# A change to a kernel

A Trainium2 kernel in raw Bass. Each change is traced through the code before it is run; then its result is given, and at the end why.

## The inputs

From the reference program:

~~~python
kernel_name = 'mk_gnn_preln_d2_gnn_r8_99bfd8'
~~~

The reference program's inputs, by name, type and shape:

~~~text
x: float32 [6250, 256]
src: int32 [100000]
dst: int32 [100000]
edge_attr_128: float32 [100000, 128]
node_vec1: float32 [6250, 1]
node_vec1_n2: float32 [6250, 1]
L0_gnn_w_in: float32 [256, 256]
L0_gnn_b_in: float32 [256]
L0_gnn_ln1_g: float32 [2, 256]
L0_gnn_ln1_b: float32 [2, 256]
L0_gnn_ln2_g: float32 [2, 256]
L0_gnn_ln2_b: float32 [2, 256]
L0_gnn_wq: float32 [2, 256, 256]
L0_gnn_bq: float32 [2, 256]
L0_gnn_wk: float32 [2, 256, 256]
L0_gnn_bk: float32 [2, 256]
L0_gnn_wv: float32 [2, 256, 256]
L0_gnn_bv: float32 [2, 256]
L0_gnn_wo: float32 [2, 256, 256]
L0_gnn_bo: float32 [2, 256]
L0_gnn_w1: float32 [2, 256, 1024]
L0_gnn_b1: float32 [2, 1024]
L0_gnn_w2: float32 [2, 1024, 256]
L0_gnn_b2: float32 [2, 256]
L1_gnn_z_in: float32 [512, 256]
L1_gnn_z_out: float32 [512, 256]
L1_gnn_W_cent: float32 [1, 256]
L1_gnn_b_cent: float32 [256]
L1_gnn_W_vor: float32 [1, 256]
L1_gnn_b_vor: float32 [256]
L1_gnn_W_sum: float32 [128, 256]
L1_gnn_b_sum: float32 [256]
~~~

## The kernel

This version passes the check below. Parts that the changes do not touch are left out, as marked.

~~~python
import concourse.bass as bass
from concourse import mybir
from contextlib import ExitStack
f32 = mybir.dt.float32
bf16 = mybir.dt.bfloat16
i32 = mybir.dt.int32
ALU = mybir.AluOpType
ACT = mybir.ActivationFunctionType
AX = mybir.AxisListType
P = 128
N = 6250
E = 100000
D = 256
H = 8
DH = D // H
# ... lines 16 to 19 left out
SCALE = float(DH) ** -0.5
# ... lines 21 to 27 left out
PAIRS = NT // 2
PT = ET // 2
GB = 8
UB = 2 * GB
NB = 56
NG = NB * GB
NI = NB * UB
# ... lines 35 to 40 stand in the diff
EG = 8
GROUPS = L * NT
YW = ED + 4
TABLES = 4
PE_AT = GB - 1
DVE_AT = 5
DUMMY = NP - P
SENTINEL = 1 << 20
assert NG >= PT + -(-N // P) - 1 and ET % 2 == 0 and NB % 2 == 0 and UB * H == P and NI % P == 0
assert GROUPS * EG * P >= E and DUMMY >= N
class Names:
# ... lines 52 to 55 left out
    def many(self, n):
        return [self.pool.pop(0) for _ in range(n)]
def gnn_kernel(nc, x, src_tiles, dst_tiles, src_rows, src_cols, edge_attr, vor_v, cent_v,
               w_in, b_in, ln1_g, ln1_b, ln2_g, ln2_b, wq, bq, wk, bk, wv, bv, wo, bo,
               w1, b1, w2, b2, z_in, z_out, w_cent, b_cent, w_vor, b_vor, w_sum, b_sum, out):
    Hd = nc.dram_tensor("h_scratch", [NPA, D], f32).ap()
    KVd = nc.dram_tensor("kv_scratch", [NPA, 2 * D], f32).ap()
    drel_d = nc.dram_tensor("drel_scratch", [NI * P], f32).ap()
    key_t = nc.dram_tensor("key_scratch", [NI * P + 2], f32)
    key_d = key_t.ap()
# ... lines 66 to 72 stand in the diff
    pool = [ctx.enter_context(nc.semaphore(f"sem{n}")) for n in range(96)]
    rows_in = ctx.enter_context(nc.semaphore("rows_in"))
    ring_in = [ctx.enter_context(nc.semaphore(f"ring_in{n}")) for n in range(2 * GB)]
    sc_s = [[ctx.enter_context(nc.semaphore(f"scatter{k}_{r}")) for r in range(TABLES)] for k in range(2)]
    zi_s = [ctx.enter_context(nc.semaphore(f"z_in{k}")) for k in range(2)]
    phase = [0]
    def sb(where, name, shape, dt=f32):
        return where.enter_context(nc.sbuf_tensor(f"{name}_{phase[0]}", shape, dt))
    def pb(where, name):
        return where.enter_context(nc.psum_tensor(f"{name}_{phase[0]}", [P, 512], f32))
    def end_phase():
        nc.gpsimd.sem_clear(range(pool[0].num, pool[-1].num + 1))
        nc.all_engine_barrier()
        phase[0] += 1
# ... lines 87 to 94 stand in the diff
        sums = sb(ctx, "sums", [P, NT * XW])
        with ExitStack() as ph:
            last_i = sb(ph, "last_i", [1, PT], i32)
            last_h = sb(ph, "last_h", [1, PT], i32)
            last_f = sb(ph, "last_f", [1, PT])
            tile_no = sb(ph, "tile_no", [1, PT])
# ... lines 101 to 129 left out
            with nc.Block() as block:
                @block.sync
                def _(sp):
# ... lines 133 to 155 left out
                    for at in (0, NI * P + 1):
                        sp.dma_start(key_d[at:at + 1].rearrange("(a n) -> a n", a=1), guard[:, :]).then_inc(stored, 16)
# ... lines 158 to 164 left out
                def _(g):
                    g.memset(ident[:, :], 0.0).then_inc(sel_base, 1)
# ... lines 167 to 190 left out
                def _(v):
# ... lines 192 to 207 left out
                    v.scalar_tensor_tensor(out=which[:, :], in0=group[:, :], scalar=-2.0, in1=unit_no[:, :],
                                           op0=ALU.mult, op1=ALU.add).then_inc(grp, 1)
# ... lines 210 to 220 left out
                    v.scalar_tensor_tensor(out=et[:, :], in0=pt[:, :], scalar=2.0, in1=which[:, :],
                                           op0=ALU.mult, op1=ALU.add).then_inc(grp, 1)
                    v.wait_ge(grp, 4)
                    v.tensor_copy(et_i[:, :], et[:, :]).then_inc(tables, 1)
                    v.tensor_tensor(out=nt[:, :], in0=group[:, :], in1=pt[:, :],
                                    op=ALU.subtract).then_inc(dve_c, 1)
                    v.wait_ge(dve_c, 4 + IC)
                    v.tensor_scalar(out=base[:, :], in0=nt[:, :], scalar1=float(P), scalar2=None,
                                    op0=ALU.mult).then_inc(dve_c, 1)
# ... lines 230 to 242 left out
                    v.scalar_tensor_tensor(out=valid[:, :, :], in0=drel[:, :, :], scalar=float(P),
                                           in1=ge0[:, :, :], op0=ALU.is_lt, op1=ALU.mult).then_inc(dve_c, 1)
                    v.wait_ge(dve_c, 7 + IC)
                    v.scalar_tensor_tensor(out=key[:, :, :], in0=drow[:, :, :], scalar=1.0,
                                           in1=valid[:, :, :], op0=ALU.add, op1=ALU.mult).then_inc(key_done, 1)
                    for c in range(IC):
                        v.wait_ge(tr_done, c + 1)
                        cols = slice(c * P, (c + 1) * P)
                        v.tensor_scalar(out=ndrel_t[:, cols], in0=(tr0, tr1)[c % 2][:, 0:P], scalar1=-1.0,
                                        scalar2=None, op0=ALU.mult)
                        v.tensor_copy(src_t[:, cols], (tr0, tr1)[c % 2][:, P:2 * P]).then_inc(tr_out, 1)
                @block.tensor
                def _(pe):
# ... lines 256 to 260 left out
                    for c in range(IC):
                        if c >= 2:
                            pe.wait_ge(tr_out, c - 1)
                        bank = (tr0, tr1)[c % 2]
                        pe.transpose(bank[:, 0:P], drel[:, c, :], ident[:, :])
                        pe.transpose(bank[:, P:2 * P], srow_f[:, c, :], ident[:, :]).then_inc(tr_done, 1)
# ... lines 267 to 274 stand in the diff
            goes_on = sb(ph, "goes_on", [NB, 1])
            chain = sb(ph, "chain", [NB, CW])
# ... lines 277 to 283 stand in the diff
                    for h in range(H):
                        sp.dma_start(win[h * UB:(h + 1) * UB, :, :],
                                     bass.AP(key_t, 0, [[P, UB], [UB * P, NB], [1, P + 2]])).then_inc(keys_in, 16)
                    sp.dma_start(first_key[:, :], bass.AP(key_t, 0, [[UB * P, NB], [1, 2]])).then_inc(first_in, 16)
                    sp.dma_start(first_drel[:, :], drel_d.rearrange("(b j) -> b j", b=NB)[:, 0:1],
                                 allow_slow_non_contiguous=True).then_inc(first_in, 16)
                    sp.wait_ge(zr, 1)
                    for r in range(TABLES):
                        for q in range(5):
# ... lines 293 to 299 stand in the diff
                @block.vector
# ... lines 301 to 313 stand in the diff
                    v.wait_ge(row_s, 1)
                    v.tensor_scalar(out=chain[:, 2 * P:CW], in0=iota_f[0:NB, :], scalar1=first_drel[:, 0:1],
                                    scalar2=goes_on[:, 0:1], op0=ALU.is_equal, op1=ALU.mult)
                    v.wait_ge(trn, 1)
                    v.tensor_scalar(out=chain[:, 0:2 * P], in0=cp[0:NB, 0:2 * P], scalar1=-BIG, scalar2=None,
                                    op0=ALU.mult).then_inc(ch_s, 1)
                    v.wait_ge(ch_s, 1)
                    v.memset(chain[:, 0:P:UB], -BIG)
                    v.memset(chain[:, P + UB - 1:2 * P:UB], -BIG).then_inc(ch_s, 1)
                @block.tensor
                def _(pe):
                    pe.wait_ge(red, 1)
                    pe.transpose(cp[0:NB, 0:P], has[:, 0, :], ident[:, :])
                    pe.transpose(cp[0:NB, P:2 * P], has[:, 1, :], ident[:, :]).then_inc(trn, 1)
            end_phase()
        def rows(d, n):
            return d[bass.ds(n * P, P), :]
        def project(l, queries=None):
            first = l < 0
            W = D if first else 3 * D
            src = x if first else Hd
            with ExitStack() as ph:
                w = sb(ph, "w", [P, 2, W])
                bias = sb(ph, "bias", [P, W])
# ... lines 338 to 355 left out
                with nc.Block() as block:
                    @block.sync
                    def _(sp):
                        if first:
                            sp.dma_start(w[:, :, :], w_in.rearrange("(c p) n -> p c n", p=P)).then_inc(w_in_s, 16)
                            sp.dma_start(bias[:, :], b_in.rearrange("(a n) -> a n", a=1).to_broadcast([P, D])).then_inc(w_in_s, 16)
                        else:
                            for j, (m, b) in enumerate(((wq, bq), (wk, bk), (wv, bv))):
                                cols = slice(j * D, (j + 1) * D)
                                sp.dma_start(w[:, :, cols], m[l].rearrange("(c p) n -> p c n", p=P)).then_inc(w_in_s, 16)
                                sp.dma_start(bias[:, cols], b[l:l + 1, :].to_broadcast([P, D])).then_inc(w_in_s, 16)
# ... lines 367 to 383 left out
                    def _(a):
                        def turned(t, k):
                            a.wait_ge(tr_s[k], t + 1)
                            a.wait_ge(mm_s[k], t)
                            a.activation(xT[:, k, :], tp[k][:, 0:D], ACT.Relu if first else ACT.Copy).then_inc(xt_s[k], 1)
# ... lines 389 to 400 left out
                    def _(g):
# ... lines 402 to 409 left out
                        g.tensor_tensor(out=rs[:, 0, :], in0=veps[:, 0, :], in1=neghalf[:, :], op=ALU.pow).then_inc(rs_s[0], 1)
                    @block.vector
                    def _(v):
                        if not first:
# ... lines 414 to 429 left out
                            v.tensor_scalar(out=bias[:, 0:D], in0=bias[:, 0:D], scalar1=SCALE, scalar2=None,
                                            op0=ALU.mult).then_inc(bias_ok, 1)
# ... lines 432 to 443 left out
                        def norm(t, k):
                            v.wait_ge(rs_s[k], t + 1)
                            v.wait_ge(tr_s[k], t)
                            v.tensor_scalar(out=xn[:, k, :], in0=hin[:, k, :], scalar1=mv[:, k, 0:1],
                                            scalar2=rs[:, k, :], op0=ALU.subtract, op1=ALU.mult).then_inc(xn_s[k], 1)
                        def results(t, k):
# ... lines 450 to 460 left out
                            at = (t * 2 + k) * QW
                            v.tensor_tensor(out=qk[:, k, :], in0=res[:, k, 0:D], in1=res[:, k, D:2 * D],
                                            op=ALU.mult).then_inc(pr_s[k], 1)
                            v.tensor_copy(queries[:, bass.ds(at, D)], res[:, k, 0:D])
                            v.wait_ge(pr_s[k], t + 1)
                            v.tensor_reduce(out=queries[:, bass.ds(at + D, H)],
                                            in_=qk[:, k, :].rearrange("p (h d) -> p h d", d=DH),
                                            axis=AX.X, op=ALU.add).then_inc(rd_s[k], 1)
# ... lines 469 to 521 left out
                skip_runtime_bounds_check_because="the table is clamped to NT - 1 and counts from 0")[1]
        def attend(l, queries):
            done = l * 32 * (NB // 2)
            LAST_N = NB + 1
            with ExitStack() as ph:
                kv = sb(ph, "kv", [P, 2 * UB, 2 * D])
# ... lines 528 to 534 stand in the diff
                hot_s = sb(ph, "hot_s", [P, 2, 4, P])
# ... lines 536 to 556 stand in the diff
                sum_p = [pb(ph, f"sum_p{j}") for j in range(2)]
                turned = pb(ph, "turned")
                small = pb(ph, "small")
# ... lines 560 to 571 stand in the diff
                        eng.wait_ge(sem, v)
                def periods(eng, period, first, last):
                    for n in range(first, 2):
                        period(n, n % 2, n // 2)
                    with eng.Fori(1, NB // 2 - 1) as t:
                        for b in range(2):
                            period(t * 2 + b, b, t)
                    for n in range(NB - 2, last + 1):
                        period(n, n % 2, n // 2)
                def message(n, g):
                    back, j = (2, g + 4) if g < 4 else (1, g - 4)
                    if isinstance(n, int) and not 0 <= n - back < NB:
                        return None
                    return back, j
                def has_scores(n):
                    return not isinstance(n, int) or n < NB
                def has_chain(n):
                    return not isinstance(n, int) or 1 <= n <= NB
                with nc.Block() as block:
                    @block.sync
                    def _(sp):
                        def load_src(n, par):
                            a = src_d[:, bass.ds(n * UB, UB)]
                            wait(sp, prod_s, n * GB - GB)
                            sp.dma_start(src_u[:, par, :], a).then_inc(src_in[par], 16)
                        def load_drow(n, f):
                            a = drel_d[bass.ds((n * UB + f * GB) * P, GB * P)].rearrange("(a n) -> a n", a=1).to_broadcast([P, GB * P])
                            wait(sp, far_q_s, n * 4 - 4 + 2 * f + 2)
                            sp.dma_start(drow[:, f, :], a).then_inc(drow_in[f], 16)
                        def period(n, par, t):
                            nxt = not isinstance(n, int) or n + 1 < NB
                            if nxt:
                                load_src(n + 1, 1 - par)
                                load_drow(n + 1, 0)
                            a = ndrel_d[:, bass.ds(n * UB, UB)]
                            wait(sp, far_s_s, n * 4 - 4)
# ... lines 608 to 624 stand in the diff
                    def _(g):
                        g.iota(unit_i[:, 0:1], [[0, 1]], base=0, channel_multiplier=1).then_inc(consts, 1)
                        def period(n, par, t):
                            g.wait_ge(src_in[par], t * 16 + 16)
                            for j in range(GB):
                                wait(g, msg_s, n * GB - 2 * GB + j + 1)
                                g.sem_inc(pool_go, 1)
                                for u in (2 * j, 2 * j + 1):
                                    slot = par * UB + u
                                    g.indirect_dma_start(
                                        out=kv[:, slot, :], out_offset=None, in_=KVd,
                                        in_offset=bass.IndirectOffsetOnAxis(ap=src_u[:, par, u:u + 1], axis=0)
                                    ).then_inc(ring_in[par * GB + j], 16)
                        periods(g, period, 0, NB - 1)
                        for pair in range(2 * GB):
                            g.wait_ge(ring_in[pair], done + 32 * (NB // 2))
                    @block.scalar
                    def _(a):
# ... lines 643 to 649 stand in the diff
                            f, c = q // 2, n * 4 + q
                            a.wait_ge(drow_in[f], n * 16 + 16)
                            wait(a, hot_q_s, c)
                            wait(a, hot_s_s, others)
                            a.activation(far[:, :], drow[:, f, (q % 2) * 4 * P:(q % 2 + 1) * 4 * P], ACT.Abs,
                                         bias=neg_p[:, 0:1]).then_inc(far_q_s, 1)
                            a.wait_ge(far_q_s, c + 1)
                            wait(a, q_s, c * 2 - 2)
                            a.activation(hot_q[:, q % 2, :, :].rearrange("p u e -> p (u e)"), far[:, :], ACT.Relu,
                                         bias=ones[:, 0:1], scale=-1.0).then_inc(hot_q_s, 1)
                        def hot_for_sums(m, par, loads, q, others):
                            c = m * 4 + q
                            a.wait_ge(ndrel_in[par], loads * 16)
                            wait(a, hot_s_s, c)
                            wait(a, hot_q_s, others)
                            for u in range(4):
                                ins = a.activation(far[:, u * P:(u + 1) * P], iota_f[:, :], ACT.Abs,
                                                   bias=ndrel_u[:, par, q * 4 + u:q * 4 + u + 1])
                            ins.then_inc(far_s_s, 1)
                            a.wait_ge(far_s_s, c + 1)
                            wait(a, sum_s, c * 2 - 2)
                            a.activation(hot_s[:, q % 2, :, :].rearrange("p u e -> p (u e)"), far[:, :], ACT.Relu,
                                         bias=ones[:, 0:1], scale=-1.0).then_inc(hot_s_s, 1)
                        def period(n, par, t):
                            for g in range(GB):
                                mj = message(n, g)
                                if mj:
                                    back, j = mj
                                    c = n * GB - back * GB + j
                                    a.wait_ge(w_s, n - back + 1)
                                    wait(a, sum_s, c - 1)
                                    a.activation(msg[:, g % 2, :, D:D + 2 * H],
                                                 W[:, (par + back) % 2, :, 2 * j:2 * j + 2].rearrange("p r u -> p u r"),
                                                 ACT.Copy).then_inc(wcopy_s, 1)
                                if g + 1 < GB and has_scores(n):
# ... lines 685 to 702 stand in the diff
                                    hot_for_q(n + 1, g // 2 - 2, n * 4 - 4 + g // 2)
                                elif g % 2 == 0 and message(n, 3 if g == 0 else 4):
                                    others = n * 4 + 2 + g // 2
                                    if isinstance(n, int):
                                        others = min(others, NB * 4)
# ... lines 708 to 711 left out
                                if g == 3 and has_chain(n):
                                    a.wait_ge(delta_s, n)
                                    wait(a, rescaled, n * 2 - 2)
                                    a.activation(scale[:, :], small[:, 2 * P + H:2 * P + 2 * H], ACT.Exp).then_inc(scale_s, 1)
                                    a.wait_ge(wT_s, n)
                                    wait(a, msg_s, n * GB - 2 * GB)
                                    wait(a, wcopy_s, n * GB - 2 * GB)
                                    a.activation(W[:, 1 - par, :, :].rearrange("p r u -> p (r u)"), turned[:, 0:2 * P],
                                                 ACT.Copy).then_inc(w_s, 1)
                        hot_for_q(0, 0, 0)
                        hot_for_q(0, 1, 0)
                        own_scores(0, 0, 0)
                        periods(a, period, 0, LAST_N)
                    @block.vector
                    def _(v):
                        for b in range(2):
# ... lines 728 to 734 stand in the diff
                        v.tensor_scalar(out=neg_p[:, :], in0=iota_p[:, :], scalar1=-1.0, scalar2=None,
                                        op0=ALU.mult).then_inc(dve_ready, 1)
# ... lines 737 to 748 stand in the diff
                        def products(n, par, t, g):
                            v.wait_ge(ring_in[par * GB + g], t * 32 + done + 32)
                            v.wait_ge(own_s, n * GB + g + 1)
                            wait(v, red_s, n * GB + g)
                            v.tensor_tensor(out=prod[:, :, :], in0=qe[g % 2][:, :, 0:D],
                                            in1=kv[:, par * UB + 2 * g:par * UB + 2 * g + 2, 0:D],
# ... lines 755 to 761 stand in the diff
                            c = n * GB - back * GB + j
                            m_par = (par + back) % 2
                            v.wait_ge(w_s, n - back + 1)
                            wait(v, sum_s, c - 1)
                            v.tensor_tensor(out=heads(msg[:, g % 2, :, 0:D]),
                                            in0=heads(kv[:, m_par * UB + 2 * j:m_par * UB + 2 * j + 2, D:2 * D]),
                                            in1=W[:, m_par, 0:H, 2 * j:2 * j + 2].rearrange("p r u -> p u r")
                                            .unsqueeze(3).to_broadcast([P, 2, H, DH]), op=ALU.mult).then_inc(msg_s, 1)
                        def add(c, g, tile):
                            v.wait_ge(sum_s, c + 1)
                            wait(v, add_s, c)
                            at = sums[:, bass.ds(tile * XW, XW)]
                            v.tensor_tensor(out=at, in0=at, in1=sum_p[g][:, 0:XW], op=ALU.add).then_inc(add_s, 1)
# ... lines 775 to 788 stand in the diff
                            v.wait_ge(chain_in, n * 16)
                            v.tensor_tensor_scan(left[0:1, par, 1:P + 1], chain[0:1, 0:P], small[0:1, 0:P], -BIG,
# ... lines 791 to 799 stand in the diff
                            v.wait_ge(chain_s, step(n, 7))
# ... lines 801 to 825 stand in the diff
                            b_par = 1 - par
                            for g in range(GB):
                                if has_chain(n):
                                    if g == 1:
                                        chain_units(n)
# ... lines 831 to 839 left out
                                if g == 0 and not (isinstance(n, int) and n == 0):
                                    tiles = registers(DVE_E, nt_dve[0:1, bass.ds(n * GB - GB, GB)])
# ... lines 842 to 844 left out
                                if before:
                                    if g == 5 and has_chain(n):
                                        v.wait_ge(rescaled, n * 2)
                                    add(lo + g, (g - 1) % 2, tiles[g])
                                if has_chain(n):
                                    if g == 4:
                                        first = tiles[5] * XW
                                        v.wait_ge(scale_s, n)
                                        wait(v, add_s, n * GB - GB)
                                        at = sums[:, bass.ds(first, D)].rearrange("p (h d) -> p h d", d=DH)
                                        v.tensor_tensor(out=at, in0=at, in1=scale[:, :].unsqueeze(2).to_broadcast([P, H, DH]),
                                                        op=ALU.mult).then_inc(rescaled, 1)
                                        at = sums[:, bass.ds(first + D, 2 * H)].rearrange("p (r h) -> p r h", h=H)
                                        v.tensor_tensor(out=at, in0=at, in1=scale[:, :].unsqueeze(1).to_broadcast([P, 2, H]),
                                                        op=ALU.mult).then_inc(rescaled, 1)
# ... lines 860 to 863 left out
                    def _(pe):
                        def spread(n, par, g, tile):
                            q, c = g // 2, n * GB + g
                            pe.wait_ge(hot_q_s, n * 4 + q + 1)
                            wait(pe, prod_s, c - 1)
# ... lines 869 to 872 left out
                        def sum_up(n, g, back, j):
# ... lines 874 to 876 left out
                            wait(pe, add_s, c - 1)
# ... lines 878 to 882 left out
                        def period(n, par, t):
                            if has_scores(n):
                                tiles = registers(PE_E, nt_pe[0:1, bass.ds(n * GB + GB, GB)])
                            for g in range(GB):
# ... lines 887 to 890 left out
                                if has_chain(n):
                                    if g == 0:
                                        pe.wait_ge(red_s, n * GB)
                                        pe.wait_ge(own_s, n * GB)
                                        wait(pe, w_s, n - 1)
                                        for r in range(2):
                                            ins = pe.transpose(turned[:, r * P:(r + 1) * P],
                                                               S[:, 1 - par, r * H:(r + 1) * H, :].rearrange("p h u -> p (h u)"),
                                                               ident[:, :])
                                        ins.then_inc(scT_s, 1)
                                    elif g == 1:
                                        pe.wait_ge(chain_s, n * CK - CK + 3)
                                        wait(pe, scale_s, n - 1)
                                        pe.transpose(small[0:1, 0:P], run_l[:, P - 1:P], ident[:, :])
                                        pe.transpose(small[0:1, P:2 * P], run_r[:, 0:1], ident[:, :]).then_inc(ends_s, 1)
                                    elif g == 2:
                                        pe.wait_ge(chain_s, n * CK - CK + 5)
                                        for i, row in enumerate((left[0:1, 1 - par, 0:P], right[0:1, 1:P + 1],
                                                                 left[0:1, 1 - par, UB:UB + P])):
                                            ins = pe.matmul(small[:, 2 * P + i:2 * P + i + 1], row, ones[0:1, 0:1],
# ... lines 911 to 919 stand in the diff
                                if g == 3 and has_chain(n):
                                    pe.wait_ge(exp_s, n)
                                    pe.transpose(turned[:, 0:P], ex[:, 0, :], ident[:, :])
                                    pe.transpose(turned[:, P:2 * P], ex[:, 1, :], ident[:, :]).then_inc(wT_s, 1)
                        pe.wait_ge(consts, 1)
                        pe.wait_ge(dve_ready, 4)
# ... lines 926 to 929 left out
        def update(l):
            FB = FF // P
            with ExitStack() as ph:
# ... lines 933 to 963 left out
                before = sb(ph, "before", [P, EG, P])
# ... lines 965 to 981 left out
                with nc.Block() as block:
                    @block.sync
                    def _(sp):
# ... lines 985 to 988 left out
                        sp.dma_start(bo_b[:, :], bo[l:l + 1, :].to_broadcast([P, D])).then_inc(w_in_s, 16)
                        sp.dma_start(b2_b[:, :], b2[l:l + 1, :].to_broadcast([P, D])).then_inc(w_in_s, 16)
# ... lines 991 to 997 left out
                        def load_edges(t, k):
                            g = l * NT + t * 2 + k
                            sp.dma_start(ea[:, k, :, 0:ED],
                                         edge_attr[bass.ds(g * P, P), :].rearrange("p (j w) -> p j w", w=ED)).then_inc(e_in[k], 16)
                            sp.dma_start(srow[:, k, :], src_rows[bass.ds(g, 1), :].to_broadcast([P, EG * P])).then_inc(e_in[k], 16)
                            sp.dma_start(scol[:, k, :], src_cols[bass.ds(g * P, P), :]).then_inc(e_in[k], 16)
# ... lines 1004 to 1025 left out
                    def _(g):
# ... lines 1027 to 1035 left out
                        def scale(t, k):
                            g.wait_ge(ve_s[k], t + 1)
                            g.tensor_tensor(out=rs[:, k, :], in0=veps[:, k, :], in1=neghalf[:, :], op=ALU.pow).then_inc(rs_s[k], 1)
# ... lines 1039 to 1073 left out
                    def _(v):
# ... lines 1075 to 1090 left out
                        def attention(t, k):
                            at = 0 if isinstance(t, int) and t == PAIRS else (t * 2 + k) * XW
                            v.wait_ge(ta_s[k], t)
                            v.tensor_tensor(out=zt[:, k, 0, :], in0=sums[:, bass.ds(at + D, H)],
                                            in1=sums[:, bass.ds(at + D + H, H)], op=ALU.add).then_inc(n_c[k], 1)
                            v.wait_ge(hv_in[k], t * 32 + 32)
                            v.tensor_tensor(out=heads(own[:, k, :]), in0=heads(vin[:, k, :]),
                                            in1=sums[:, bass.ds(at + D + H, H)].unsqueeze(2).to_broadcast([P, H, DH]),
                                            op=ALU.mult).then_inc(n_c[k], 1)
                            v.wait_ge(n_c[k], t * 6 + 1)
                            v.scalar_tensor_tensor(out=zt[:, k, 1, :], in0=zt[:, k, 0, :], scalar=0.0, in1=zt[:, k, 0, :],
                                                   op0=ALU.is_equal, op1=ALU.add).then_inc(n_c[k], 1)
# ... lines 1103 to 1108 left out
                            v.tensor_tensor(out=heads(att[:, k, :]), in0=heads(agg[:, k, :]),
                                            in1=zt[:, k, 2, :].unsqueeze(2).to_broadcast([P, H, DH]),
                                            op=ALU.mult).then_inc(n_c[k], 1)
# ... lines 1112 to 1125 left out
                        def norm(t, k):
                            v.wait_ge(rs_s[k], t + 1)
                            v.wait_ge(tx_s[k], t)
                            v.tensor_scalar(out=xn[:, k, :], in0=h1[:, k, :], scalar1=mv[:, k, 0:1],
                                            scalar2=rs[:, k, :], op0=ALU.subtract, op1=ALU.mult).then_inc(xn_s[k], 1)
# ... lines 1131 to 1136 left out
                        def repeats(t, k):
                            at = (t * 2 + k) * S3N
                            v.wait_ge(e_in[k], t * 48 + 48)
                            v.tensor_copy(scol_f[:, k, :], scol[:, k, :]).then_inc(s3_c, 1)
                            v.wait_ge(s3_c, at + 1)
# ... lines 1142 to 1145 left out
                            v.wait_ge(s3_c, at + 2)
# ... lines 1147 to 1150 left out
                            v.tensor_scalar(out=away[:, k, 0, :], in0=scol_f[:, k, :], scalar1=-1.0, scalar2=dummy[:, 0:1],
                                            op0=ALU.mult, op1=ALU.add).then_inc(s3_c, 1)
# ... lines 1153 to 1183 left out
                    def _(a):
# ... lines 1185 to 1192 left out
                        def gelu(t, k):
                            a.wait_ge(w2_d[k], t)
                            for f in range(2):
                                a.wait_ge(w1_d[k], t * 2 + f + 1)
                                for b in range(4):
                                    j = f * 4 + b
                                    ins = a.activation(uT[:, k, j, :], w1_p[f][:, b * P:(b + 1) * P], ACT.Gelu,
                                                       bias=b1_c[:, j:j + 1])
# ... lines 1201 to 1304 left out
        def finish():
            with ExitStack() as ph:
# ... lines 1307 to 1344 left out
                with nc.Block() as block:
# ... lines 1346 to 1427 left out
                    def _(a):
                        def begin(t, k):
# ... lines 1430 to 1441 left out
                    def _(pe):
                        pe.wait_ge(w_in_s, 16 * 6)
                        def begin(t, k):
# ... lines 1445 to 1514 left out
~~~

## The check

Each version is built for the chip and then run in the instruction-level simulator with its race detector on. The run must end, and the outputs must be finite and agree with the reference within bounds. A version can fail by a data race, a semaphore race, a deadlock, NaN or inf, wrong values, a read of memory that it has not written, or a refusal by the build. The simulator fills memory that was never written with NaN and refuses most reads of bytes that still belong to an earlier tile.

## Change 1, to the kernel above

~~~diff
--- before.py
+++ after.py
@@ -35,6 +35,7 @@
 IC = NI // P
 RW = P + 1
 CW = 3 * P
+MW = RW + 3 * P
 BIG = 2.0 ** 126
 QW = D + H
 XW = D + 2 * H + 1
@@ -66,7 +67,7 @@
     nt_d = nc.dram_tensor("nt_scratch", [NI], i32).ap()
     src_d = nc.dram_tensor("src_scratch", [P, NI], i32).ap()
     ndrel_d = nc.dram_tensor("ndrel_scratch", [P, NI], f32).ap()
-    reset_d = nc.dram_tensor("reset_scratch", [NB * P, RW], bf16).ap()
+    mask_d = nc.dram_tensor("mask_scratch", [P, NB * MW], bf16).ap()
     chain_d = nc.dram_tensor("chain_scratch", [NB, CW], f32).ap()
     sum_d = [nc.dram_tensor(f"sum_scratch{r}", [NP, YW], f32).ap() for r in range(TABLES)]
     ctx = ExitStack()
@@ -87,8 +88,8 @@
     with ctx:
         ident = sb(ctx, "ident", [P, P])
         iota_f = sb(ctx, "iota_f", [P, P])
-        iota_p = sb(ctx, "iota_p", [P, 1])
-        neghalf = sb(ctx, "neghalf", [P, 1])
+        columns = sb(ctx, "columns", [P, 2])
+        iota_p, neghalf = columns[:, 0:1], columns[:, 1:2]
         ones = sb(ctx, "ones", [P, P])
         nt_rows = sb(ctx, "nt_rows", [2, NG + GB], i32)
         nt_pe, nt_dve = nt_rows[0:1, :], nt_rows[1:2, :]
@@ -267,8 +268,7 @@
             end_phase()
         with ExitStack() as ph:
             win = sb(ph, "win", [P, NB, P + 2])
-            ne = sb(ph, "ne", [P, NB, RW])
-            resets = sb(ph, "resets", [P, NB, RW], bf16)
+            masks = sb(ph, "masks", [P, NB, MW], bf16)
             has = sb(ph, "has", [P, 2, NB])
             first_key = sb(ph, "first_key", [NB, 2])
             first_drel = sb(ph, "first_drel", [NB, 1])
@@ -277,7 +277,7 @@
             zeros = sb(ph, "zeros", [P, 10 * YW])
             cp = pb(ph, "cp")
             s = Names(pool)
-            keys_in, first_in, ne_s, res_s, red, trn, row_s, ch_s, zr, z_done = s.many(10)
+            keys_in, first_in, ne_s, ns_s, res_s, red, trn, row_s, ch_s, zr, z_done = s.many(11)
             with nc.Block() as block:
                 @block.sync
                 def _(sp):
@@ -293,7 +293,7 @@
                             sp.dma_start(sum_d[r][q * 10 * P:(q + 1) * 10 * P, :].rearrange("(p a) w -> p (a w)", p=P),
                                          zeros[:, :]).then_inc(z_done, 16)
                     sp.wait_ge(res_s, 1)
-                    sp.dma_start(reset_d.rearrange("(b p) e -> p b e", p=P), resets[:, :, :]).then_inc(z_done, 16)
+                    sp.dma_start(mask_d, masks[:, :, :].rearrange("p b e -> p (b e)")).then_inc(z_done, 16)
                     sp.wait_ge(ch_s, 2)
                     sp.dma_start(chain_d, chain[:, :]).then_inc(z_done, 16)
                     sp.wait_ge(z_done, 16 * (5 * TABLES + 2))
@@ -301,13 +301,22 @@
                 def _(v):
                     v.memset(zeros[:, :], 0.0).then_inc(zr, 1)
                     v.wait_ge(keys_in, 16 * H)
-                    v.tensor_tensor(out=ne[:, :, :], in0=win[:, :, 1:P + 2], in1=win[:, :, 0:RW],
+                    for edge, at in ((0, RW), (P + 1, RW + P)):
+                        v.tensor_tensor(out=masks[:, :, at:at + P], in0=win[:, :, 1:P + 1],
+                                        in1=win[:, :, edge:edge + 1].to_broadcast([P, NB, P]),
+                                        op=ALU.not_equal).then_inc(ne_s, 1)
+                    v.tensor_tensor(out=masks[:, :, 0:RW], in0=win[:, :, 1:P + 2], in1=win[:, :, 0:RW],
                                     op=ALU.not_equal).then_inc(ne_s, 1)
-                    v.wait_ge(ne_s, 1)
-                    v.tensor_scalar(out=resets[:, :, :], in0=ne[:, :, :], scalar1=-BIG, scalar2=None,
+                    v.wait_ge(ne_s, 2)
+                    v.tensor_copy(has[:, 0, :], masks[:, :, RW + P - 1])
+                    v.tensor_copy(has[:, 1, :], masks[:, :, RW + P]).then_inc(red, 1)
+                    v.wait_ge(ne_s, 3)
+                    v.wait_ge(red, 1)
+                    v.tensor_scalar(out=masks[:, :, RW + 2 * P:MW], in0=masks[:, :, 0:P], scalar1=BIG, scalar2=-BIG,
+                                    op0=ALU.mult, op1=ALU.add).then_inc(ns_s, 1)
+                    v.wait_ge(ns_s, 1)
+                    v.tensor_scalar(out=masks[:, :, 0:RW + 2 * P], in0=masks[:, :, 0:RW + 2 * P], scalar1=-BIG, scalar2=None,
                                     op0=ALU.mult).then_inc(res_s, 1)
-                    v.tensor_reduce(out=has[:, 0, :], in_=ne[:, :, 0:P], axis=AX.X, op=ALU.max)
-                    v.tensor_reduce(out=has[:, 1, :], in_=ne[:, :, 1:RW], axis=AX.X, op=ALU.max).then_inc(red, 1)
                     v.wait_ge(first_in, 32)
                     v.tensor_tensor(out=goes_on[:, :], in0=first_key[:, 0:1], in1=first_key[:, 1:2],
                                     op=ALU.is_equal).then_inc(row_s, 1)
@@ -528,7 +537,9 @@
                 src_u = sb(ph, "src_u", [P, 2, UB], i32)
                 ndrel_u = sb(ph, "ndrel_u", [P, 2, UB])
                 drow = sb(ph, "drow", [P, 2, GB * P])
-                resets = sb(ph, "resets", [P, RW], bf16)
+                masks = sb(ph, "masks", [P, MW], bf16)
+                neg_ident = sb(ph, "neg_ident", [P, P])
+                ident_b = sb(ph, "ident_b", [P, P], bf16)
                 chain = sb(ph, "chain", [1, CW])
                 far = sb(ph, "far", [P, 4 * P])
                 hot_q = sb(ph, "hot_q", [P, 2, 4, P])
@@ -536,21 +547,16 @@
                 prod = sb(ph, "prod", [P, 2, D])
                 S = sb(ph, "S", [P, 2, 2 * H, UB])
                 msg = sb(ph, "msg", [P, 2, 2, XW])
-                sc = sb(ph, "sc", [P, 2, P])
                 run_r = sb(ph, "run_r", [P, P])
                 run_l = sb(ph, "run_l", [P, P])
-                not_start = sb(ph, "not_start", [P, P], bf16)
                 ex = sb(ph, "ex", [P, 2, P])
                 W = sb(ph, "W", [P, 2, 2 * H, UB])
                 left = sb(ph, "left", [1, 2, P + UB])
                 right = sb(ph, "right", [1, P + 1])
-                start = sb(ph, "start", [P, 2])
-                carry = sb(ph, "carry", [P, 1])
+                cols = sb(ph, "cols", [P, 8])
+                begin, not_first, unit_f, neg_p = cols[:, 0:3], cols[:, 3:6], cols[:, 6:7], cols[:, 7:8]
                 top = sb(ph, "top", [1, H])
-                not_first = sb(ph, "not_first", [P, 3])
                 unit_i = sb(ph, "unit_i", [P, 2], i32)
-                unit_f = sb(ph, "unit_f", [P, 1])
-                neg_p = sb(ph, "neg_p", [P, 1])
                 delta = sb(ph, "delta", [1, H])
                 scale = sb(ph, "scale", [P, H])
                 qe = [ph.enter_context(nc.psum_tensor(f"qe{j}_{l}", [P, 2, 512], f32)) for j in range(2)]
@@ -560,12 +566,13 @@
                 s = Names(pool)
                 consts, dve_ready, pool_go = s.many(3)
                 src_in, ndrel_in, drow_in = s.many(2), s.many(2), s.many(2)
-                resets_in, chain_in = s.many(2)
+                masks_in, chain_in = s.many(2)
                 far_q_s, hot_q_s, far_s_s, hot_s_s = s.many(4)
                 q_s, own_s, prod_s, red_s, msg_s, wcopy_s, sum_s, add_s = s.many(8)
-                scT_s, sc_ready, not_start_s, chain_s, ends_s, cols_s = s.many(6)
+                scT_s, shift_s, chain_s, ends_s, cols_s = s.many(5)
                 exp_s, wT_s, w_s, delta_s, scale_s, rescaled = s.many(6)
-                CK = 15
+                CK = 11
+                own_mask, in_run, out_run = slice(RW + 2 * P, MW), slice(RW, RW + P), slice(RW + P, RW + 2 * P)
                 DVE_E, PE_E = mybir.EngineType.DVE, mybir.EngineType.PE
                 def wait(eng, sem, v):
                     if not isinstance(v, int) or v > 0:
@@ -608,17 +615,16 @@
                             sp.dma_start(ndrel_u[:, par, :], a).then_inc(ndrel_in[par], 16)
                             if nxt:
                                 load_drow(n + 1, 1)
-                            r, c = reset_d[bass.ds(n * P, P), :], chain_d[bass.ds(n, 1), :]
-                            wait(sp, chain_s, n * CK)
-                            wait(sp, not_start_s, n)
-                            sp.dma_start(resets[:, :], r).then_inc(resets_in, 16)
+                            r, c = mask_d[:, bass.ds(n * MW, MW)], chain_d[bass.ds(n, 1), :]
+                            wait(sp, shift_s, n)
+                            sp.dma_start(masks[:, :], r).then_inc(masks_in, 16)
                             wait(sp, scale_s, n)
                             sp.dma_start(chain[:, :], c).then_inc(chain_in, 16)
                         load_src(0, 0)
                         load_drow(0, 0)
                         load_drow(0, 1)
                         periods(sp, period, 0, NB - 1)
-                        for sem, n in ((resets_in, NB), (chain_in, NB), (src_in[0], NB // 2), (src_in[1], NB // 2),
+                        for sem, n in ((masks_in, NB), (chain_in, NB), (src_in[0], NB // 2), (src_in[1], NB // 2),
                                        (ndrel_in[0], NB // 2), (ndrel_in[1], NB // 2), (drow_in[0], NB), (drow_in[1], NB)):
                             sp.wait_ge(sem, 16 * n)
                     @block.gpsimd
@@ -643,7 +649,7 @@
                         a.wait_ge(dve_ready, 4)
                         def own_scores(n, par, g):
                             a.wait_ge(q_s, n * GB + g + 1)
-                            wait(a, scT_s, n - 1)
+                            wait(a, shift_s, n - 1)
                             a.activation(S[:, par, H:2 * H, 2 * g:2 * g + 2].rearrange("p h u -> p u h"),
                                          qe[g % 2][:, :, D:QW], ACT.Copy).then_inc(own_s, 1)
                         def hot_for_q(n, q, others):
@@ -685,18 +691,10 @@
                                     own_scores(n, par, g + 1)
                                 if g + 1 == GB and has_scores(n + 1):
                                     own_scores(n + 1, 1 - par, 0)
-                                if g == 0 and has_chain(n):
-                                    a.wait_ge(scT_s, n)
-                                    wait(a, chain_s, n * CK - CK)
-                                    a.activation(sc[:, :, :].rearrange("p r e -> p (r e)"), turned[:, 0:2 * P],
-                                                 ACT.Copy).then_inc(sc_ready, 1)
-                                    a.wait_ge(resets_in, n * 16)
-                                    a.activation(not_start[:, :], resets[:, 0:P], ACT.Copy, bias=-BIG,
-                                                 scale=-1.0).then_inc(not_start_s, 1)
                                 if g == 3 and has_chain(n):
-                                    a.wait_ge(chain_s, n * CK)
-                                    flat = ex[:, :, :].rearrange("p r e -> p (r e)")
-                                    a.activation(flat, flat, ACT.Exp).then_inc(exp_s, 1)
+                                    a.wait_ge(shift_s, n)
+                                    a.activation(ex[:, :, :].rearrange("p r e -> p (r e)"), turned[:, 0:2 * P],
+                                                 ACT.Exp).then_inc(exp_s, 1)
                                 if g in (1, 3) and has_scores(n):
                                     hot_for_q(n, g // 2 + 2, n * 4 - 4 + g // 2)
                                 elif g in (5, 7) and has_scores(n + 1):
@@ -728,7 +726,7 @@
                             v.memset(msg[:, b, :, D + 2 * H:XW], 1.0)
                         v.memset(left[:, :, :], -BIG)
                         v.memset(right[:, :], -BIG)
-                        v.memset(carry[:, :], -BIG).then_inc(dve_ready, 1)
+                        v.memset(begin[:, :], -BIG).then_inc(dve_ready, 1)
                         v.wait_ge(consts, 1)
                         v.tensor_scalar(out=unit_i[:, 1:2], in0=unit_i[:, 0:1], scalar1=UB - 1, scalar2=None,
                                         op0=ALU.bitwise_and)
@@ -737,12 +735,14 @@
                         v.wait_ge(dve_ready, 2)
                         v.tensor_copy(unit_f[:, :], unit_i[:, 1:2]).then_inc(dve_ready, 1)
                         v.wait_ge(dve_ready, 3)
+                        v.tensor_scalar(out=neg_ident[:, :], in0=ident[:, :], scalar1=-1.0, scalar2=None, op0=ALU.mult)
+                        v.tensor_copy(ident_b[:, :], ident[:, :])
                         v.tensor_scalar(out=not_first[:, 0:1], in0=unit_f[:, :], scalar1=0.0, scalar2=-BIG,
-                                        op0=ALU.is_gt, op1=ALU.mult)
-                        v.tensor_scalar(out=not_first[:, 1:2], in0=unit_f[:, :], scalar1=0.0, scalar2=-BIG,
                                         op0=ALU.is_equal, op1=ALU.mult)
-                        v.tensor_scalar(out=not_first[:, 2:3], in0=unit_f[:, :], scalar1=float(UB - 1), scalar2=-BIG,
-                                        op0=ALU.is_equal, op1=ALU.mult).then_inc(dve_ready, 1)
+                        v.tensor_scalar(out=not_first[:, 1:2], in0=unit_f[:, :], scalar1=float(UB - 1), scalar2=-BIG,
+                                        op0=ALU.is_equal, op1=ALU.mult)
+                        v.tensor_scalar(out=not_first[:, 2:3], in0=unit_f[:, :], scalar1=0.0, scalar2=-BIG,
+                                        op0=ALU.is_gt, op1=ALU.mult).then_inc(dve_ready, 1)
                         v.wait_ge(dve_ready, 4)
                         def heads(ap):
                             return ap.rearrange("p u (h d) -> p u h d", d=DH)
@@ -755,7 +755,7 @@
                                             op=ALU.mult).then_inc(prod_s, 1)
                         def scores(n, par, g):
                             v.wait_ge(prod_s, n * GB + g + 1)
-                            wait(v, scT_s, n - 1)
+                            wait(v, shift_s, n - 1)
                             v.tensor_reduce(out=S[:, par, 0:H, 2 * g:2 * g + 2].rearrange("p h u -> p u h"),
                                             in_=heads(prod[:, :, :]), axis=AX.X, op=ALU.add).then_inc(red_s, 1)
                         def messages(n, par, g, back, j):
@@ -775,14 +775,15 @@
                         def step(i, k):
                             return i * CK - CK + k
                         def chain_units(n):
-                            v.wait_ge(sc_ready, n)
-                            v.tensor_tensor(out=run_r[:, :], in0=sc[:, 0, :], in1=sc[:, 1, :], op=ALU.max).then_inc(chain_s, 1)
-                            v.wait_ge(resets_in, n * 16)
+                            v.wait_ge(scT_s, n)
+                            wait(v, wT_s, n - 1)
+                            v.tensor_reduce(out=ex[:, 0, :], in_=turned[:, 0:2 * P].rearrange("p (r e) -> p e r", e=P),
+                                            axis=AX.X, op=ALU.max).then_inc(chain_s, 1)
+                            v.wait_ge(masks_in, n * 16)
                             v.wait_ge(chain_s, step(n, 1))
-                            v.tensor_tensor_scan(run_l[:, :], resets[:, 0:P], run_r[:, :], carry[:, 0:1], ALU.add, ALU.max
+                            v.tensor_tensor_scan(run_l[:, :], masks[:, 0:P], ex[:, 0, :], begin[:, 2:3], ALU.add, ALU.max
                                                  ).then_inc(chain_s, 1)
-                            v.wait_ge(chain_s, step(n, 2))
-                            v.tensor_tensor_scan(run_r[:, ::-1], resets[:, 1:RW][:, ::-1], run_r[:, ::-1], -BIG, ALU.add, ALU.max
+                            v.tensor_tensor_scan(run_r[:, ::-1], masks[:, 1:RW][:, ::-1], ex[:, 0, ::-1], -BIG, ALU.add, ALU.max
                                                  ).then_inc(chain_s, 1)
                         def chain_rows(n, par):
                             v.wait_ge(ends_s, n)
@@ -791,9 +792,8 @@
                                                  ALU.add, ALU.max).then_inc(chain_s, 1)
                             v.tensor_tensor_scan(right[0:1, 0:P][:, ::-1], chain[0:1, P:2 * P][:, ::-1],
                                                  small[0:1, P:2 * P][:, ::-1], -BIG, ALU.add, ALU.max).then_inc(chain_s, 1)
-                            v.wait_ge(not_start_s, n)
-                            v.tensor_tensor(out=sc[:, 1, :], in0=sc[:, 1, :], in1=not_start[:, :],
-                                            op=ALU.add).then_inc(chain_s, 1)
+                            v.wait_ge(chain_s, step(n, 3))
+                            v.tensor_tensor(out=ex[:, 1, :], in0=run_l[:, :], in1=run_r[:, :], op=ALU.max).then_inc(chain_s, 1)
                             old = left[0:1, 1 - par, UB:P + 1:UB]
                             v.wait_ge(chain_s, step(n, 5))
                             v.tensor_tensor(out=top[:, :], in0=old, in1=right[0:1, 0:P:UB], op=ALU.max).then_inc(chain_s, 1)
@@ -801,25 +801,14 @@
                             v.tensor_tensor(out=delta[:, :], in0=old, in1=top[:, :], op=ALU.subtract).then_inc(chain_s, 1)
                         def chain_edges(n):
                             v.wait_ge(cols_s, n)
-                            v.tensor_tensor(out=start[:, 0:1], in0=small[:, 2 * P:2 * P + 1], in1=not_first[:, 1:2],
-                                            op=ALU.add).then_inc(chain_s, 1)
-                            v.tensor_tensor(out=start[:, 1:2], in0=small[:, 2 * P + 1:2 * P + 2], in1=not_first[:, 2:3],
-                                            op=ALU.add).then_inc(chain_s, 1)
-                            v.tensor_tensor(out=carry[:, :], in0=small[:, 2 * P + 2:2 * P + 3], in1=not_first[:, 0:1],
+                            v.tensor_tensor(out=begin[:, :], in0=small[:, 2 * P:2 * P + 3], in1=not_first[:, :],
                                             op=ALU.add).then_inc(chain_s, 1)
                             v.wait_ge(chain_s, step(n, 9))
-                            v.tensor_tensor_scan(run_l[:, :], resets[:, 0:P], run_l[:, :], start[:, 0:1], ALU.add, ALU.max
-                                                 ).then_inc(chain_s, 1)
+                            v.scalar_tensor_tensor(out=ex[:, 0, :], in0=masks[:, in_run], scalar=begin[:, 0:1],
+                                                   in1=ex[:, 1, :], op0=ALU.add, op1=ALU.max).then_inc(chain_s, 1)
                             v.wait_ge(chain_s, step(n, 10))
-                            v.tensor_tensor_scan(run_r[:, ::-1], resets[:, 1:RW][:, ::-1], run_r[:, ::-1], start[:, 1:2],
-                                                 ALU.add, ALU.max).then_inc(chain_s, 1)
-                            v.wait_ge(chain_s, step(n, 13))
-                            v.tensor_tensor(out=run_l[:, :], in0=run_l[:, :], in1=run_r[:, :], op=ALU.max).then_inc(chain_s, 1)
-                            wait(v, wT_s, n - 1)
-                            v.wait_ge(chain_s, step(n, 14))
-                            v.tensor_tensor(out=ex[:, :, :], in0=sc[:, :, :],
-                                            in1=run_l[:, :].unsqueeze(1).to_broadcast([P, 2, P]),
-                                            op=ALU.subtract).then_inc(chain_s, 1)
+                            v.scalar_tensor_tensor(out=run_l[:, :], in0=masks[:, out_run], scalar=begin[:, 1:2],
+                                                   in1=ex[:, 0, :], op0=ALU.add, op1=ALU.max).then_inc(chain_s, 1)
                         def period(n, par, t):
                             lo = n * GB - GB - DVE_AT
                             tiles = ()
@@ -911,9 +900,19 @@
                                                             start=True, stop=True)
                                         ins.then_inc(cols_s, 1)
                                     elif g == 3:
-                                        pe.wait_ge(chain_s, n * CK - CK + 11)
+                                        pe.wait_ge(chain_s, n * CK - CK + 8)
                                         pe.matmul(small[:, 2 * P + H:2 * P + 2 * H], chain[0:1, 2 * P:3 * P], delta[0:1, :],
                                                   start=True, stop=True).then_inc(delta_s, 1)
+                                        pe.wait_ge(chain_s, n * CK)
+                                        for r in range(2):
+                                            pe.matmul(turned[:, r * P:(r + 1) * P],
+                                                      S[:, 1 - par, r * H:(r + 1) * H, :].rearrange("p h u -> p (h u)"),
+                                                      ident[:, :], start=(r == 0), stop=False)
+                                        for r in range(2):
+                                            pe.matmul(turned[:, r * P:(r + 1) * P], neg_ident[:, :], run_l[:, :],
+                                                      start=False, stop=False)
+                                        pe.matmul(turned[:, P:2 * P], ident_b[:, :], masks[:, own_mask],
+                                                  start=False, stop=True).then_inc(shift_s, 1)
                                 mj = message(n, g)
                                 if mj:
                                     sum_up(n, g, *mj)
~~~

### Trace

1. The diff, hunk by hunk.
 - Constants: `MW = RW + 3 * P` = 129 + 384 = 513.
 - `reset_d` becomes `mask_d` [P, 56*513], bf16.
 - `iota_p` and `neghalf` become slices of `columns`.
 - Setup buffers: `ne` and `resets` become one bf16 `masks`; `ns_s` is added to the names.
 - Setup store: `mask_d` is written after `res_s`.
 - Setup vector code: two edge comparisons, `has` by copies, then in-place scaling.
 - Attend buffers: `masks`, `neg_ident`, `ident_b` and `cols` are new; `sc`, `not_start`, `start`, `carry` and others go.
 - Attend names: `shift_s` replaces `sc_ready` and `not_start_s`; `CK` goes 15 to 11.
 - Sync: the mask load waits on `shift_s`.
 - Scalar: the score copy and `not_start` go; Exp reads `turned`.
 - Vector: constants, then `scores`, `chain_units`, `chain_rows`, `chain_edges`.
 - Tensor, g == 3: the wait before the delta matmul goes from +11 to +8; five matmuls into `turned` are added.

2. Setup masks. Do the in-place writes overtake a reader? The edge comparisons give `ne_s` 1 and 2, the neighbour comparison 3. The `has` copies wait for 2 and raise `red`. The own mask waits for 3 and reads columns 0:128 as 0/1; it gives 0 where keys differ and -BIG elsewhere, what `not_start` gave. The scaling of columns 0:385 waits on `ns_s` 1, and `red` 1 was met earlier. The DMA waits on `res_s`, and all these writes are issued earlier on the in-order Vector queue. Closed.

3. Meaning of the masks. `in_run` is -BIG where key i differs from the preceding unit's last key, `out_run` the same for the following unit's first. For sorted edges that equals the accumulated resets, unless a unit holds invalid keys, valid ones and invalid ones again. That needs a whole node tile's edges in under 128 slots; the average is near 2048. `has` is then the same as the old maximum. No fault shows.

4. Magnitudes. `begin` can be -BIG - BIG = -2^127; with one more mask, -1.5*2^127, still finite in fp32. `run_l` always includes a real score, so `neg_ident` times `run_l` has no inf. -2^126 is exact in bf16. Closed.

5. Chain counts for trip n. `chain_units`: max 1, left scan 2, right scan 3. `chain_rows`: left row 4, right row 5, `ex[:, 1]` 6, top 7, delta 8. `chain_edges`: begin 9, `ex[:, 0]` 10, `run_l` 11. That is CK = 11. Tensor waits +3 at g 1 and +5 at g 2, matching the scans and rows. `step(n, 9)` and `step(n, 10)` match too.

6. Accumulation in `turned`. The r = 0 matmul has start and clears the bits of the bank; r = 1 without start therefore overwrites columns 128:256. The Trainium skill's PSUM page gives this as a valid idiom for disjoint columns of one bank. The -`run_l` and own-mask matmuls then add. Columns 0:128 never get stop, which the same page says has no observable effect on hardware. Of the accesses to `turned`, the Vector maximum is chain 1, below the `n * CK` wait; Exp waits on `shift_s` n; the later transposes wait on `exp_s`, and Scalar's copy into `W` on `wT_s` n. Closed.

7. Buffer reuse. The mask load in period n waits for `shift_s` n, after the last Tensor read of trip n, which itself follows Vector's chain 11. `S` writers wait for `shift_s` n - 1. `ex[:, 0]` is rewritten only after `wT_s` n - 1. Period 0 loads once, and trip 1 waits for 16; trip 56 waits for 896. No loss.

8. The bank `small`. It is one [P, 512] fp32 tensor, 2 KiB, a single bank. At g 2 Tensor writes columns 256..258 and raises `cols_s`. At g 3 it now runs `pe.wait_ge(chain_s, n * CK - CK + 8)` and then writes `small[:, 2 * P + H:2 * P + 2 * H]`, columns 264..271. Vector, after `v.wait_ge(cols_s, n)`, runs `begin` with `in0=small[:, 2 * P:2 * P + 3]`, which is count 9. Is that read ordered before the delta matmul? For n = 1 the wait is for 8, which is delta's subtraction, finished without `cols_s`; the read raises 9. Count 8 does not cover it.

9. What did the old wait cover? In the old count the three column reads were 9, 10 and 11, and Tensor waited for +11. All readers of `small` were finished before the write. The new single read is 9 and the wait was lowered to 8, so that edge is gone.

10. Could another wait order them? Between g 2 and g 3 Tensor has `sum_up` and perhaps `spread`. Those wait on `add_s`, `prod_s` and, by its role, message counts. The lines that place `chain_rows` and `chain_edges` in Vector's period are left out, so an indirect edge from a later Vector instruction cannot be fully excluded. For n = 56, `has_scores` is false, so a spread would have no product to wait for. The `chain_s` n*CK wait comes after the delta matmul on Tensor's queue. No printed line closes it.

11. Does it matter that the columns differ? The skill's PSUM page says a Tensor write and a Vector read of one bank and quadrant collide even at disjoint columns, and that the guard goes by bank and quadrant, not by address. Both accesses cover all four quadrants. The Exp into `scale` also follows `delta_s`, so its Scalar read of the same bank can likewise meet the Vector read.

12. Space in attend. With NT taken as 50 and rows rounded to 32 bytes: `kv` 65536, `sums` 54624 and `queries` about 52800 give 172960. The remaining printed tiles add about 39.9 KB, near 212.8 KB against about 208 KiB. Lines that fix NT and the `queries` shape are left out. This change adds about 96 bytes, so the merged columns leave it just inside on these figures; a refusal is possible but not shown.

13. Forecast. Deadlock is not seen: delta, the cols and `run_l` form a forward chain. Values hold. The lowered wait leaves the Tensor write to bank `small` unordered with Vector's read for `begin`, from the first chain trip on; that bank conflict is what should be met first.

Verdict before the run: it fails with a data race (chance of passing: 8 in 100).

### Result

The version failed with a data race.

~~~text
PsumBankConflict: PSUM bank conflict (core 0): PE WRITE(small_4) and the earlier DVE READ(small_4) both use PSUM bank 7, partitions 0-31, and nothing orders them: the earlier instruction is DVE instruction #834 and engine PE is only synchronized with DVE instructions through #832.
Prior Instruction I-2625 : DVE TensorTensor wait:S[sem27]>=1 out=[dt.float32@cols_4_set:[[8, 128], [1, 3]]] in=[dt.float32@small_4_set+256:[[512, 128], [1, 3]], dt.float32@cols_4_set+3:[[8, 128], [1, 3]]] op=AluOpType.add  update:S[sem25]++1
Current Instruction I-4057 :  PE Matmult wait:S[sem25]>=8 out=[dt.float32@small_4_set+264:[[512, 128], [1, 8]]] in=[dt.float32@delta_4_set:[[8, 1], [1, 8]], dt.float32@chain_4_set+256:[[384, 1], [1, 128]]] start_tensor_calc=True stop_tensor_calc=True tile_size=(32, 128) tile_position=(0, 0)  update:S[sem31]++1
~~~

## Trying a fix

Steps 8 and 9 found this fault. DVE #834 is the `begin` addition, reading `small` from column 256 as count 9; PE's I-4057 writes column 264 after `S[sem25]>=8`, with PE synchronized with DVE only through #832. The wait must count that read: 9 instead of 8.

~~~diff
--- before.py
+++ after.py
@@ -901,5 +901,5 @@
                                         ins.then_inc(cols_s, 1)
                                     elif g == 3:
-                                        pe.wait_ge(chain_s, n * CK - CK + 8)
+                                        pe.wait_ge(chain_s, n * CK - CK + 9)
                                         pe.matmul(small[:, 2 * P + H:2 * P + 2 * H], chain[0:1, 2 * P:3 * P], delta[0:1, :],
                                                   start=True, stop=True).then_inc(delta_s, 1)
~~~

Count 9 is raised by the `begin` addition itself, so its read of bank 7 ends before the delta matmul. That addition needs only `cols_s`, raised at g 2, so no cycle appears; a stricter wait for `n * CK` follows anyway. Space and counts stay unchanged. The remaining risk is a hidden fault in the new accumulation into `turned`, whose first 128 columns never get a stop, or in values; a pass is likelier. Chance of passing: 77 in 100.

The patched version passed the check.

The pass confirms that waiting for count 9 orders the pair in the simulator; the patched version was not run on a chip. It cures the fault and gives up the delta matmul's overlap with the `begin` addition and with some of the Vector work queued between the subtraction into `delta` and that addition. The feared fault in `turned` did not show. "needs only `cols_s`" holds for that addition's printed wait; Vector's in-order queue also puts it behind earlier Vector work. That no cycle appears rested on left-out lines, which place `chain_edges` in Vector's period; the pass settles it.

## Why change 1 failed

The deciding rule is the Trainium skill's PSUM page: a TensorE write and a VectorE access in one bank and quadrant collide even at disjoint columns, so the guard goes by bank and quadrant. Before the change the `+ 11` wait kept it, covering all three column reads. By that page a chip would be harmed too if the two overlap: an error status, and mostly wrong data for the reader.

The trace in hindsight. Steps 8 and 9 decided it. The last sentence of step 11 proves false.

Step 10 left open an indirect edge in left-out lines, and partly guessed what `sum_up` waits for; "nothing orders them" settles that. Step 12 assumed NT and the `queries` shape; the program was built, so its possible refusal is settled.

Step 11's second conflict, the Exp read of `small` against the `begin` read, was not there. Earlier in the same g == 3 Scalar runs `a.wait_ge(shift_s, n)`, and Tensor raises `shift_s` only after its wait for `n * CK`, which covers count 9. Scalar's queue is in order, so the Exp into `scale` follows the `begin` read in the failing version too.

To carry over. When steps on a counting semaphore are merged and its waits renumbered, check for each wait which reads and writes the old number covered, and include another engine's accesses to other columns in the same PSUM bank and quadrant, not only the operand the instruction needs.
